# A change to a kernel

A Trainium2 kernel in raw Bass. Each change is traced through the code before it is run; then its result is given, and at the end why.

## The inputs

From the reference program:

~~~python
kernel_name = 'mk_hybrid_d1_jaxref_r8_7be352'
~~~

The reference program's inputs, by name, type and shape:

~~~text
L0_attn_a_x: float32 [2, 512, 256]
L0_attn_a_qkv: float32 [256, 768]
L0_attn_a_o_proj: float32 [256, 256]
L0_attn_a_gamma: float32 [256]
L0_attn_a_beta: float32 [256]
L0_attn_b_D_param: float32 [256]
L0_attn_b_log_dt: float32 [256]
L0_attn_b_A_real_log: float32 [256, 8]
L0_attn_b_A_imag: float32 [256, 8]
L0_attn_b_C_re: float32 [256, 8]
L0_attn_b_C_im: float32 [256, 8]
L0_ffn_gate_w: float32 [256, 768]
L0_ffn_up_w: float32 [256, 768]
L0_ffn_down_w: float32 [768, 256]
L0_ffn_gate_scale: float32 [768]
L0_ffn_up_scale: float32 [768]
L0_ffn_down_scale: float32 [256]
~~~

## The kernel

This version passes the check below. Parts that the changes do not touch are left out, as marked.

~~~python
from contextlib import ExitStack
import numpy as np
import concourse.bass as bass
from concourse import mybir
F32 = mybir.dt.float32
F16 = mybir.dt.float16
BF16 = mybir.dt.bfloat16
U32 = mybir.dt.uint32
I32 = mybir.dt.int32
ALU = mybir.AluOpType
ACT = mybir.ActivationFunctionType
AX_X = mybir.AxisListType.X
P = 128
EPS = 1e-5
MASKED = -3.0e38
WARM_UP = 14
WARM_BETWEEN = 8
ROUND = 1.5 * 2.0**23
FP8_LARGEST = 464.0
LOG2E = float(np.float32(np.log2(np.e)))
LN2_HI = 0.693145751953125
LN2_LO = float(np.log(2.0) - LN2_HI)
TWO_PI = [6.28125, 0.0019340515136718750, float(2 * np.pi - 6.28125 - 0.0019340515136718750)]
PI_BELOW = float(np.nextafter(np.float32(np.pi), np.float32(0)))
def hybrid_layer(nc, x, qkv, o_proj, gamma, beta, d_param, log_dt, a_real_log, a_imag, c_re, c_im,
                 gate_w, up_w, down_w, gate_scale, up_scale, down_scale, out):
    B, S, H = x.shape
    KEY = qkv.shape[1] // 3
    I = gate_w.shape[1]
    N = a_imag.shape[1]
    T = S // P
    C = H // P
    M = I // P
    K = B * T
    HN = C * N
    assert KEY == H and C == 2 and T == 4 and B == 2 and H * 2 == 512
    ctx = ExitStack()
    with ctx:
        def sb(name, shape, dt=F32):
            return ctx.enter_context(nc.sbuf_tensor(name, shape, dt))
        def sem(name):
            return ctx.enter_context(nc.semaphore(name))
# ... lines 43 to 51 left out
        qkv_sb = sb("qkv_sb", [P, C, 3 * KEY])
        wo_sb = sb("wo_sb", [P, C, H])
        w_turned = sb("w_turned", [P, 3, C, H])
        wqk = sb("wqk", [P, C, H])
        wvo = sb("wvo", [P, C, H])
        xn_cols = sb("xn_cols", [P, B, C, S])
        g_cols = sb("g_cols", [P, B, C, S])
        v_rows = sb("v_rows", [P, B, T, H])
# ... lines 60 to 75 left out
        down_scale_all = sb("down_scale_all", [P, H])
        ident = sb("ident", [P, P])
        ident16 = sb("ident16", [P, P], BF16)
        ones = sb("ones", [P, P])
        ones16 = sb("ones16", [P, 2], BF16)
        mask = sb("mask", [P, P], BF16)
        neg_half = sb("neg_half", [P, K])
        pos_half = sb("pos_half", [P, M])
        param_rows = sb("param_rows", [4 * C, P])
        params = sb("params", [P, 4 * C])
        gammas, betas, log_dts, d_params = (params[:, C * n:C * n + C] for n in range(4))
        scale_rows = sb("scale_rows", [2 * M, P])
        scales = sb("scales", [P, 2 * M])
        gate_scales, up_scales = scales[:, 0:M], scales[:, M:2 * M]
        stats = sb("stats", [P, 4, K, 6])
        mean_var = sb("mean_var", [P, 4, K, 2])
        var_eps = sb("var_eps", [P, 5, K])
# ... lines 93 to 104 left out
        FUSED = 4
        fused = sb("fused", [P, FUSED, S])
        f_head = sb("f_head", [P, M, S], F16)
        f_tail = sb("f_tail", [P, M, S], F16)
        s4d_in = sb("s4d_in", [P, 4, HN])
        e_in = sb("e_in", [P, HN + C])
        s4d = sb("s4d", [P, 40, HN + C])
        two_k = sb("two_k", [P, HN + C], I32)
        taps = sb("taps", [P, 2, C])
        taps_all = sb("taps_all", [P, 2, H])
        x_lag = sb("x_lag", [P, T, H])
        psum = ctx.enter_context(nc.psum_tensor("psum", [P, 8, 512], F32))
        x_loaded = [sem(f"x_loaded{n}") for n in range(K // 2)]
        q_loaded, k_loaded, v_loaded, wo_loaded = sem("q_loaded"), sem("k_loaded"), sem("v_loaded"), sem("wo_loaded")
        params_loaded, scales_loaded = sem("params_loaded"), sem("scales_loaded")
        a_loaded, c_loaded = sem("a_loaded"), sem("c_loaded")
        angle_ready, omega_loaded = sem("angle_ready"), sem("omega_loaded")
        w_loaded = [sem("gate_loaded"), sem("up_loaded"), sem("down_loaded")]
        down_scale_loaded = sem("down_scale_loaded")
        taps_spread, taps_loaded, out_stored = sem("taps_spread"), sem("taps_loaded"), sem("out_stored")
        pool_step = sem("pool_step")
        ident_ready, consts_ready = sem("ident_ready"), sem("consts_ready")
        params_turned, params_ready = sem("params_turned"), sem("params_ready")
        scales_turned, scales_ready = sem("scales_turned"), sem("scales_ready")
        dve_step = sem("dve_step")
        stats_ready = [sem(f"stats_ready{n}") for n in range(4)]
        rstd_ready = [sem(f"rstd_ready{n}") for n in range(4)]
        shift_ready = [sem(f"shift_ready{n}") for n in range(4)]
        std_ready, z2_ready, mean_back = sem("std_ready"), sem("z2_ready"), sem("mean_back")
        z_ready, z_by_act, z_turned = sem("z_ready"), sem("z_by_act"), sem("z_turned")
        xn_by_act, xn_by_dve = sem("xn_by_act"), sem("xn_by_dve")
        w_turned_pe, w_turned_ready = sem("w_turned_pe"), sem("w_turned_ready")
        wqk_made, wvo_made, wqk_ready, wvo_ready = sem("wqk_made"), sem("wvo_made"), sem("wqk_ready"), sem("wvo_ready")
        g_made, g_by_act, g_by_dve = sem("g_made"), sem("g_by_act"), sem("g_by_dve")
        v_made, v_by_act, v_by_dve = sem("v_made"), sem("v_by_act"), sem("v_by_dve")
# ... lines 140 to 153 left out
        f_tail_by_pool, f_tail_by_dve = sem("f_tail_by_pool"), sem("f_tail_by_dve")
        down_made, down_read = sem("down_made"), sem("down_read")
        x2_ready, x3_ready, lag_ready, x4_by_pool, x4_by_dve = sem("x2_ready"), sem("x3_ready"), sem("lag_ready"), sem("x4_by_pool"), sem("x4_by_dve")
        tanh_in, tanh_out, trig_in, trig_out, magnitude_ready, taps_ready = sem("tanh_in"), sem("tanh_out"), sem("trig_in"), sem("trig_out"), sem("magnitude_ready"), sem("taps_ready")
        POOL_TAILS = [(1, 3, 4), (1, 2, 4), (1, 2, 4), (1, 3, 4)]
        DVE_TAILS = [tuple(m for m in range(M) if m not in tiles) for tiles in POOL_TAILS]
        BANK_WT, BANK_WQK, BANK_WVO, BANK_PARAMS, BANK_SCALES, BANK_NORMS = [4, 5, 3], 2, 3, 7, 4, 5
        BANK_Z = [[0, 1], [4, 5]]
        BANK_G = [[6, 7], [0, 1]]
        BANK_V = [[2, 3], [4, 5]]
        BANK_S, BANK_PT, BANK_O = [6, 7], [2, 3], [0, 1]
        raws = (gate_raw, up_raw, down_raw)
        I_ALL = slice(0, C * I)
        def flat(tensor):
            return tensor[:].rearrange("p c n -> p (c n)")
        lifted = (flat(x2)[:, I_ALL], flat(scaled_down)[:, I_ALL], flat(down_raw))
        BANK_H, BANK_GATE, BANK_UP, BANK_DOWN = [4, 5], [6, 2], [7, 3], [0, 1]
# ... lines 171 to 175 left out
        def _(sp):
            def load_x(n):
                sp.dma_start(x_in[:, 2 * n:2 * n + 2, :], x_tiles[:, 2 * n:2 * n + 2, :]).then_inc(x_loaded[n], 16)
            def load_chunks(to, array, loaded):
                sp.dma_start(to, array.rearrange("(c p) n -> p c n", p=P)).then_inc(loaded, 16)
            def load_rows(to, vectors, loaded):
                at = 0
                for vector in vectors:
                    n = vector.shape[0] // P
                    sp.dma_start(to[at:at + n, :], vector.rearrange("(m p) -> m p", p=P)).then_inc(loaded, 16)
                    at += n
            load_x(0)
            load_chunks(qkv_sb[:, :, 0:KEY], qkv[:, 0:KEY], q_loaded)
            load_x(1)
            load_chunks(qkv_sb[:, :, KEY:2 * KEY], qkv[:, KEY:2 * KEY], k_loaded)
            load_rows(param_rows, (gamma, beta, log_dt, d_param), params_loaded)
            load_chunks(qkv_sb[:, :, 2 * KEY:], qkv[:, 2 * KEY:], v_loaded)
            load_x(2)
            load_x(3)
            load_chunks(wo_sb[:], o_proj, wo_loaded)
            load_rows(scale_rows, (gate_scale, up_scale), scales_loaded)
            load_chunks(gate_raw[:], gate_w, w_loaded[0])
            load_chunks(up_raw[:], up_w, w_loaded[1])
            load_chunks(down_raw[:], down_w, w_loaded[2])
            sp.dma_start(down_scale_all[:], down_scale.partition_broadcast(P)).then_inc(down_scale_loaded, 16)
            def store(tiles):
                sp.dma_start(out_tiles[:, tiles, :], x4[:, tiles, :]).then_inc(out_stored, 16)
            for k in (0, 2):
                sp.wait_ge(x4_by_pool, k + 2)
                store(slice(k, k + 2))
            for t in (0, 2):
                sp.wait_ge(x4_by_pool, T + t // 2 + 1)
                sp.wait_ge(x4_by_dve, t // 2 + 1)
                store(slice(T + t, T + t + 2))
            sp.wait_ge(out_stored, 16 * (K // 2))
        @block.gpsimd
        def _(pool):
            count = [0]
            def step(ins):
                count[0] += 1
                ins.then_inc(pool_step, 1)
                pool.wait_ge(pool_step, count[0])
            step(pool.memset(ident[:], 0.0))
            pool.affine_select(out=ident[:], in_=ident[:], compare_op=ALU.not_equal, fill=1.0, base=0,
                               pattern=[[-1, P]], channel_multiplier=1).then_inc(ident_ready, 1)
            step(pool.memset(neg_half[:], -0.5))
            def load_s4d(n, array, loaded):
                pool.dma_start(s4d_in[:, n, :].rearrange("p (c n) -> p c n", c=C),
                               array.rearrange("(c p) n -> p c n", p=P)).then_inc(loaded, 16)
            def inverse_std(n, k, count=1, twice=False, negative_mean=False, with_std=False):
                pool.wait_ge(stats_ready[n], k + count)
# ... lines 227 to 242 left out
            def mark(ins):
                count[0] += 1
                ins.then_inc(pool_step, 1)
            def settle():
                pool.wait_ge(pool_step, count[0])
            at = lambda n: s4d[:, n, 0:HN]
            omega, cr, ci, decay = s4d_in[:, 1, :], s4d_in[:, 2, :], s4d_in[:, 3, :], at(7)
            def product(n, left, right, op=ALU.mult):
                mark(pool.tensor_tensor(at(n), left, right, op))
            def taps_begin():
# ... lines 253 to 293 left out
            def taps_end():
                parts = [s4d[:, n, 0:HN].rearrange("p (c n) -> p c n", c=C) for n in (33, 37)]
                width = N
                while width > 1:
                    width //= 2
                    for part in parts:
                        mark(pool.tensor_tensor(part[:, :, 0:width], part[:, :, 0:width], part[:, :, width:2 * width], ALU.add))
                    settle()
                mark(pool.tensor_scalar(s4d[:, 38, 0:C], parts[0][:, :, 0], 2.0, 1.0, ALU.mult, ALU.mult))
                settle()
                pool.tensor_tensor(taps[:, 0, :], s4d[:, 38, 0:C], d_params, ALU.add)
                pool.tensor_scalar(taps[:, 1, :], parts[1][:, :, 0], 2.0, 1.0, ALU.mult, ALU.mult).then_inc(taps_ready, 1)
            def constants():
                load_s4d(2, c_re, c_loaded)
                load_s4d(3, c_im, c_loaded)
                pool.memset(pos_half[:], 0.5)
                pool.memset(ones16[:], 1.0)
                pool.memset(ones[:], 1.0)
                step(pool.memset(mask[:], 0.0))
                pool.affine_select(out=mask[:], in_=mask[:], compare_op=ALU.is_ge, fill=MASKED, base=0,
                                   pattern=[[-1, P]], channel_multiplier=1)
                pool.tensor_copy(ident16[:], ident[:]).then_inc(consts_ready, 1)
            def x_plus_scales():
                step(pool.tensor_scalar(var_eps[:, 4, :], mean_var[:, 0, :, 1], EPS, 1.0, ALU.add, ALU.mult))
                step(pool.tensor_tensor(rstd[:, 4, :], var_eps[:, 4, :], neg_half[:], ALU.pow))
                pool.tensor_scalar(one_rstd[:], rstd[:, 4, :], 1.0, 1.0, ALU.add, ALU.mult)
                step(pool.tensor_tensor(mean_rstd[:, 0, :], mean_var[:, 0, :, 0], rstd[:, 4, :], ALU.mult))
                pool.tensor_scalar(neg_x_plus[:], mean_rstd[:, 0, :], -1.0, 1.0, ALU.mult,
                                   ALU.mult).then_inc(x_plus_scales_ready, 1)
            pieces = [slice(S * n, S * n + S) for n in range(C * I // S)]
            def round_weight(w, rounded, ready):
                pool.wait_ge(grid_ready, w + 1)
                for part in pieces:
                    mark(pool.tensor_tensor(lifted[w][:, part], flat(raws[w])[:, part], grid[w][:, part], ALU.add))
                settle()
                for part in pieces:
                    last = pool.tensor_tensor(flat(rounded)[:, part], lifted[w][:, part], grid[w][:, part], ALU.subtract)
                last.then_inc(ready, 1)
            def angle_squares():
                pool.wait_ge(trig_in, 1)
                mark(pool.tensor_tensor(at(27), decay, decay, ALU.mult))
                mark(pool.tensor_tensor(at(28), omega, omega, ALU.mult))
                pool.wait_ge(trig_out, 1)
                pool.tensor_scalar(at(15), at(10), -1.0, 1.0, ALU.mult, ALU.add)
                mark(pool.tensor_scalar(at(14), at(10), 2.0, 1.0, ALU.mult, ALU.mult))
                settle()
                pool.tensor_tensor(at(28), at(27), at(28), ALU.add).then_inc(angle_ready, 1)
# ... lines 341 to 363 left out
            def tail(n, m):
                pool.wait_ge(f_head_ready, M * n + m + 1)
                pool.tensor_tensor(f_tail[:, m, :], fused[:, m % FUSED, :], f_head[:, m, :],
                                   ALU.subtract).then_inc(f_tail_by_pool, 1)
            def residual(n, new, old, tiles, ready):
                for k in tiles:
                    pool.wait_ge(down_read, K * n + k + 1)
                    pool.tensor_tensor(new[:, k, :], scaled_down[:, k, :], old[:, k, :], ALU.add).then_inc(ready, 1)
            def lag_tap(t):
                pool.wait_ge(taps_loaded, 1)
                pool.wait_ge(z2_ready, t + 1)
                pool.tensor_tensor(x_lag[:, t, :], normed[:, t, :], taps_all[:, 1, :], ALU.mult).then_inc(lag_ready, 1)
# ... lines 376 to 398 left out
        @block.scalar
        def _(act):
            def turned(w):
                act.wait_ge(w_turned_pe, w + 1)
                act.activation(w_turned[:, w, :, :].rearrange("p c n -> p (c n)"), psum[:, BANK_WT[w], :],
                               ACT.Copy).then_inc(w_turned_ready, 1)
            def xn_chunk(b):
                act.wait_ge(params_ready, 1)
                act.wait_ge(z_turned, C * b + 1)
                act.activation(xn_cols[:, b, 0, :], psum[:, BANK_Z[b][0], :], ACT.Identity, scale=gammas[:, 0:1],
                               bias=betas[:, 0:1]).then_inc(xn_by_act, 1)
            def g_part(b):
                act.wait_ge(g_made, C * b + 1)
                act.activation(g_cols[:, b, 0, :], psum[:, BANK_G[b][0], :], ACT.Copy,
                               scale=float(KEY) ** -0.5).then_inc(g_by_act, 1)
            def v_part(b):
                act.wait_ge(v_made, 2 * b + 1)
                act.activation(v_rows[:, b, 0:2, :].rearrange("p t n -> p (t n)"), psum[:, BANK_V[b][0], :],
                               ACT.Copy).then_inc(v_by_act, 1)
            act.dma_start(e_in[:, 0:HN].rearrange("p (c n) -> p c n", c=C),
                          a_real_log.rearrange("(c p) n -> p c n", p=P)).then_inc(a_loaded, 16)
            with nc.allow_non_contiguous_dma(reason="256 time steps, one per partition"):
                act.dma_start(e_in[:, HN:HN + C], log_dt.rearrange("(c p) -> p c", p=P)).then_inc(a_loaded, 16)
            act.dma_start(s4d_in[:, 1, :].rearrange("p (c n) -> p c n", c=C),
                          a_imag.rearrange("(c p) n -> p c n", p=P)).then_inc(omega_loaded, 16)
            turned(0)
            turned(1)
            act.wait_ge(tanh_in, 1)
            act.activation(s4d[:, 3, :], s4d[:, 2, :], ACT.Tanh, scale=0.5).then_inc(tanh_out, 1)
            act.wait_ge(wqk_made, 1)
            act.activation(wqk[:].rearrange("p c n -> p (c n)"), psum[:, BANK_WQK, :], ACT.Copy).then_inc(wqk_ready, 1)
            xn_chunk(0)
            turned(2)
            for k in range(T, K):
                act.wait_ge(shift_ready[0], k - T + 1)
                act.activation(normed[:, k, :], x_in[:, k, :], ACT.Identity, scale=rstd[:, 0, k:k + 1],
                               bias=neg_mean_rstd[:, 0, k:k + 1]).then_inc(z_by_act, 1)
            g_part(0)
            act.wait_ge(wvo_made, 1)
            act.activation(wvo[:].rearrange("p c n -> p (c n)"), psum[:, BANK_WVO, :], ACT.Copy).then_inc(wvo_ready, 1)
            xn_chunk(1)
            act.wait_ge(trig_in, 1)
            act.activation(s4d[:, 10, 0:HN], s4d[:, 8, 0:HN], ACT.Tanh, scale=0.5)
            act.activation(s4d[:, 11, 0:HN], s4d[:, 9, 0:HN], ACT.Sin)
            act.activation(s4d[:, 12, 0:HN], s4d[:, 9, 0:HN], ACT.Sin, scale=0.5).then_inc(trig_out, 1)
            v_part(0)
            act.wait_ge(scales_turned, 1)
            act.activation(scales[:], psum[:, BANK_SCALES, 0:2 * M], ACT.Copy).then_inc(scales_ready, 1)
            def square_weights(w):
                act.wait_ge(w_loaded[w], 16)
                act.activation(square[w][:], flat(raws[w]), ACT.Square).then_inc(squares_ready, 1)
            def add_norm(k):
                act.wait_ge(x_plus_scales_ready, 1)
                act.activation(x_plus[:, k, :], x_in[:, k, :], ACT.Identity, scale=one_rstd[:, k:k + 1],
                               bias=neg_x_plus[:, k:k + 1]).then_inc(x_plus_ready, 1)
            def normalise(n, k, source):
                t = k % T
                act.wait_ge(shift_ready[n], k + 1)
                act.activation(h_rows[:, k % T, :], source[:, k, :], ACT.Identity, scale=rstd[:, n, k:k + 1],
                               bias=neg_mean_rstd[:, n, k:k + 1]).then_inc(h_ready[t // 2], 1)
            def exp_scores(k):
                W = P * (k % T + 1)
                act.wait_ge(max_ready, k + 1)
                if k >= 2:
                    act.wait_ge(probs_turned, k - 1)
                act.activation(probs[:, k % 2, 0:W], psum[:, BANK_S[k % 2], 0:W], ACT.Exp,
                               bias=neg_max[:, k:k + 1], accum_out=row_sum[:, k:k + 1]).then_inc(probs_ready, 1)
            def copy_probs(k):
                W = P * (k % T + 1)
                act.wait_ge(probs_turned, k + 1)
                if k >= 2:
                    act.wait_ge(attn_made, k - 1)
                act.activation(probs_cols[:, k % 2, 0:W], psum[:, BANK_PT[k % 2], 0:W],
                               ACT.Copy).then_inc(probs_cols_ready, 1)
            def copy_h(n):
                for c in range(C):
                    act.wait_ge(h_turned, C * n + c + 1)
                    act.activation(h_head[:, c, :], psum[:, BANK_H[c], :], ACT.Copy).then_inc(h_head_ready, 1)
            square_weights(0)
            exp_scores(0)
# ... lines 479 to 496 left out
            def gate(n, m):
                act.wait_ge(gate_made, M * n + m + 1)
                act.activation(gated[:, m % 2, :], psum[:, BANK_GATE[m % 2], :], ACT.Silu,
                               scale=gate_scales[:, m:m + 1]).then_inc(gated_ready, 1)
            def head(n, m):
                act.wait_ge(fused_ready, M * n + m + 1)
                act.activation(f_head[:, m, :], fused[:, m % FUSED, :], ACT.Copy).then_inc(f_head_ready, 1)
            def copy_taps():
                act.wait_ge(taps_spread, 1)
                act.activation(taps_all[:].rearrange("p k h -> p (k h)"), psum[:, BANK_DOWN[1], :],
                               ACT.Copy).then_inc(taps_loaded, 1)
            def z_rows(k):
                act.wait_ge(shift_ready[2], k + 1)
                act.activation(normed[:, k, :], x2[:, k, :], ACT.Identity, scale=rstd[:, 2, k:k + 1],
                               bias=neg_mean_rstd[:, 2, k:k + 1]).then_inc(z2_ready, 1)
            def put_mean_back(k):
                act.activation(x3[:, k, :], x3[:, k, :], ACT.Identity, scale=1.0,
                               bias=mean_var[:, 2, k, 0:1]).then_inc(mean_back, 1)
            for n in range(2 * B):
# ... lines 516 to 555 left out
                head(n, 5)
        @block.vector
        def _(dve):
            count = [0]
            def step(ins):
                count[0] += 1
                ins.then_inc(dve_step, 1)
                dve.wait_ge(dve_step, count[0])
            def mark(ins):
                count[0] += 1
                ins.then_inc(dve_step, 1)
            def settle():
                dve.wait_ge(dve_step, count[0])
            def tile_stats(n, tiles, source):
                for k in tiles:
                    mark(dve.bn_stats(stats[:, n, k, :], source[:, k, :]))
                settle()
                for k in tiles:
                    dve.bn_aggr(mean_var[:, n, k, :], stats[:, n, k, :]).then_inc(stats_ready[n], 1)
            def normalise(tiles):
                for k in tiles:
                    dve.wait_ge(rstd_ready[0], k + 1)
                    dve.tensor_scalar(normed[:, k, :], x_in[:, k, :], mean_var[:, 0, k, 0:1], rstd[:, 0, k:k + 1],
                                      ALU.subtract, ALU.mult).then_inc(z_ready, 1)
            def first_stats(k):
                dve.wait_ge(x_loaded[k // 2], 16)
                tile_stats(0, [k, k + 1], x_in)
            def xn_chunk(b):
                dve.wait_ge(params_ready, 1)
                dve.wait_ge(z_turned, C * b + 2)
                dve.tensor_scalar(xn_cols[:, b, 1, :], psum[:, BANK_Z[b][1], :], gammas[:, 1:2], betas[:, 1:2],
                                  ALU.mult, ALU.add).then_inc(xn_by_dve, 1)
            def g_chunk(b):
                dve.wait_ge(g_made, C * b + 2)
                dve.tensor_scalar(g_cols[:, b, 1, :], psum[:, BANK_G[b][1], :], float(KEY) ** -0.5, None,
                                  ALU.mult).then_inc(g_by_dve, 1)
            def v_half(b):
                dve.wait_ge(v_made, 2 * b + 2)
                dve.tensor_copy(v_rows[:, b, 2:4, :].rearrange("p t n -> p (t n)"),
                                psum[:, BANK_V[b][1], :]).then_inc(v_by_dve, 1)
            W2 = HN + C
            st = lambda n, w=HN: s4d[:, n, 0:w]
            def exp_reduce():
                dve.wait_ge(a_loaded, 32)
                step(dve.tensor_scalar(st(0, W2), e_in[:], LOG2E, ROUND, ALU.mult, ALU.add))
                step(dve.tensor_scalar(st(0, W2), st(0, W2), -ROUND, None, ALU.add))
                step(dve.scalar_tensor_tensor(out=st(1, W2), in0=st(0, W2), scalar=-LN2_HI, in1=e_in[:], op0=ALU.mult, op1=ALU.add))
                step(dve.scalar_tensor_tensor(out=st(2, W2), in0=st(0, W2), scalar=-LN2_LO, in1=st(1, W2), op0=ALU.mult, op1=ALU.add))
                step(dve.tensor_scalar(st(4, W2), st(0, W2), -127.0, 128.0, ALU.max, ALU.min))
                dve.tensor_scalar(two_k[:], st(4, W2), 127.0, 2.0**23, ALU.add, ALU.mult).then_inc(tanh_in, 1)
            def exp_finish():
                dve.wait_ge(tanh_in, 1)
                dve.wait_ge(tanh_out, 1)
                step(dve.tensor_scalar(st(4, W2), st(3, W2), -1.0, 1.0, ALU.mult, ALU.add))
                step(dve.reciprocal(st(5, W2), st(4, W2)))
                step(dve.scalar_tensor_tensor(out=st(6, W2), in0=st(3, W2), scalar=1.0, in1=st(5, W2), op0=ALU.add, op1=ALU.mult))
                step(dve.tensor_tensor(st(7, W2), st(6, W2), two_k[:].bitcast(F32), ALU.mult))
            def exp_times_dt():
                dve.wait_ge(omega_loaded, 16)
                for c in range(C):
                    dt = s4d[:, 7, HN + c:HN + c + 1]
                    cs = slice(N * c, N * c + N)
                    dve.tensor_scalar(s4d[:, 8, cs], s4d[:, 7, cs], dt, -1.0, ALU.mult, ALU.mult)
                    mark(dve.tensor_scalar(s4d[:, 13, cs], s4d_in[:, 1, cs], dt, None, ALU.mult))
                settle()
            def reduce_angle():
                step(dve.tensor_scalar(st(14), st(13), 1.0 / (2.0 * np.pi), ROUND, ALU.mult, ALU.add))
                step(dve.tensor_scalar(st(14), st(14), -ROUND, None, ALU.add))
                for part in TWO_PI:
                    step(dve.scalar_tensor_tensor(out=st(13), in0=st(14), scalar=-part, in1=st(13), op0=ALU.mult, op1=ALU.add))
                dve.tensor_scalar(st(9), st(13), -PI_BELOW, PI_BELOW, ALU.max, ALU.min).then_inc(trig_in, 1)
            def magnitude():
                dve.wait_ge(angle_ready, 1)
                dve.reciprocal(st(16), st(15))
                dve.reciprocal(st(29), st(28)).then_inc(magnitude_ready, 1)
            def weight_grid(w):
                dve.wait_ge(w_loaded[w], 16)
                step(dve.tensor_scalar(grid[w][:].bitcast(U32), flat(raws[w]).bitcast(U32), 0x7F800000, None, ALU.bitwise_and))
                dve.tensor_scalar(grid[w][:], grid[w][:], 2.0**-6, 1.5 * 2.0**20, ALU.max, ALU.mult).then_inc(grid_ready, 1)
            halves = [slice(M * H // 2 * n, M * H // 2 * (n + 1)) for n in range(2)]
            def lift_down():
                dve.wait_ge(grid_ready, 3)
                for part in halves:
                    mark(dve.tensor_tensor(flat(down_raw)[:, part], flat(down_raw)[:, part], grid[2][:, part], ALU.add))
            def lower_down():
                settle()
                for part in halves:
                    last = dve.tensor_tensor(flat(down_q)[:, part], flat(down_raw)[:, part], grid[2][:, part], ALU.subtract)
                last.then_inc(down_rounded, 1)
            def largest_weight(w):
                rounded = (gate16, up16, down_q)[w]
                mark(dve.tensor_reduce(largest[:, w:w + 1], flat(rounded), AX_X, ALU.max, apply_absolute_value=True))
            def mark_beyond():
                settle()
                step(dve.tensor_reduce(largest[:, 3:4], largest[:, 0:3], AX_X, ALU.max))
                dve.tensor_scalar(beyond[:, 0:1], largest[:, 3:4], FP8_LARGEST, None, ALU.is_gt).then_inc(beyond_ready, 1)
# ... lines 652 to 659 left out
            def read_norms():
                dve.wait_ge(norms_made, 1)
                mark(dve.tensor_scalar(bound[:, 0, :], psum[:, BANK_NORMS, 0:M], 2.26, 5e-4, ALU.mult, ALU.add))
                dve.tensor_scalar(bound[:, 1, :], psum[:, BANK_NORMS, M:2 * M], 2.26, 5e-4, ALU.mult,
                                  ALU.add).then_inc(norms_read, 1)
# ... lines 665 to 674 left out
            def fit_powers():
                dve.wait_ge(bound_ready, 1)
                step(dve.tensor_scalar(bound[:, 5, :].bitcast(U32), bound[:, 4, :].bitcast(U32), 0x7F800000, None, ALU.bitwise_and))
                step(dve.tensor_scalar(bound[:, 6, :], bound[:, 5, :], 2.0**-80, 2.0**-14, ALU.max, ALU.mult))
                step(dve.reciprocal(bound[:, 7, :], bound[:, 6, :]))
                dve.tensor_tensor(up_scales_fit[:], up_scales, bound[:, 7, :], ALU.mult).then_inc(fit_ready, 1)
            def h_tails(n):
                for c in range(C):
                    dve.wait_ge(h_head_ready, C * n + c + 1)
                    dve.tensor_tensor(h_tail[:, c, :], psum[:, BANK_H[c], :], h_head[:, c, :],
                                      ALU.subtract).then_inc(h_tail_ready, 1)
            def row_max(k):
                dve.wait_ge(scores_made, k + 1)
                dve.tensor_reduce(neg_max[:, k:k + 1], psum[:, BANK_S[k % 2], 0:P * (k % T + 1)], AX_X, ALU.max,
                                  negate=True).then_inc(max_ready, 1)
            def attention_out(k):
# ... lines 691 to 693 left out
                dve.wait_ge(x_plus_ready, k + 1)
                dve.scalar_tensor_tensor(out=x1[:, k, :], in0=psum[:, BANK_O[k % 2], 0:H], scalar=inv_sum[:, k:k + 1],
                                         in1=x_plus[:, k, :], op0=ALU.mult, op1=ALU.add).then_inc(x1_ready, 1)
                dve.wait_ge(x1_ready, k + 1)
                tile_stats(1, [k], x1)
            first_stats(0)
            normalise((0, 1))
            first_stats(2)
            exp_reduce()
            normalise((2, 3))
            dve.wait_ge(params_turned, 1)
            dve.tensor_copy(params[:], psum[:, BANK_PARAMS, 0:4 * C]).then_inc(params_ready, 1)
            exp_finish()
            xn_chunk(0)
            first_stats(T)
            first_stats(T + 2)
            exp_times_dt()
            reduce_angle()
            weight_grid(0)
            g_chunk(0)
            weight_grid(1)
            xn_chunk(1)
            weight_grid(2)
            lift_down()
            row_max(0)
            v_half(0)
            lower_down()
            g_chunk(1)
# ... lines 722 to 738 left out
            def ffn_scale(j):
                k, t = j % K, j % T
                dve.wait_ge(down_made, j // 2 + 1)
                dve.tensor_tensor(scaled_down[:, k, :], psum[:, BANK_DOWN[t // 2], H * (t % 2):H * (t % 2) + H],
                                  down_scale_all[:], ALU.mult).then_inc(down_read, 1)
            def x2_stats(tiles):
                dve.wait_ge(x2_ready, tiles[-1] + 1)
                tile_stats(2, tiles, x2)
            def x3_stats(tiles):
                dve.wait_ge(x3_ready, tiles[-1] + 1)
                tile_stats(3, tiles, x3)
# ... lines 750 to 775 left out
            def tail(n, m):
                dve.wait_ge(f_head_ready, M * n + m + 1)
                dve.tensor_tensor(f_tail[:, m, :], fused[:, m % FUSED, :], f_head[:, m, :],
                                  ALU.subtract).then_inc(f_tail_by_dve, 1)
            for n in range(2 * B):
# ... lines 781 to 807 left out
                for m in range(M):
                    if n == 0 or m > 0:
                        fuse(n, m)
                    if n == 3 and m == 1:
                        tail(n, 0)
                    if m in DVE_TAILS[n] and (n == 0 or m > 0):
                        tail(n, m)
                    if n == 0 and m == 1:
                        dve.wait_ge(gate_up_ready, 2)
                        largest_weight(1)
                    if n == 0 and m == 3:
                        dve.wait_ge(down_rounded, 1)
                        largest_weight(2)
                if n == 0:
                    mark_beyond()
            def add_x3(t):
                k = T + t
                dve.wait_ge(down_read, K + k + 1)
                dve.scalar_tensor_tensor(out=x4[:, k, :], in0=scaled_down[:, k, :], scalar=mean_var[:, 2, k, 0:1],
                                         in1=x3[:, k, :], op0=ALU.add, op1=ALU.add).then_inc(x4_by_dve, 1)
# ... lines 828 to 832 left out
        def _(pe):
            def column(bank, start, width):
                return psum[:, bank, start:start + width]
            pe.wait_ge(ident_ready, 1)
            def warm_up(times):
                for n in range(times):
                    pe.transpose(column(BANK_NORMS, 0, P), ident[:], ident[:])
            warm_up(WARM_UP)
            def turn_w(w, loaded):
                pe.wait_ge(loaded, 16)
                for kc in range(C):
                    for c in range(C):
                        last = pe.transpose(column(BANK_WT[w], kc * H + c * P, P),
                                            qkv_sb[:, c, w * KEY + kc * P:w * KEY + kc * P + P], ident[:])
                last.then_inc(w_turned_pe, 1)
            def fold(bank, left, right):
                for c in range(C):
                    for kc in range(C):
                        last = pe.matmul(column(bank, c * H, H), w_turned[:, left, kc, c * P:c * P + P], right(kc),
                                         start=(kc == 0), stop=(kc == C - 1))
                return last
            def turn_z(b, tiles=range(T)):
                for t in tiles:
                    pe.wait_ge(z_by_act if b else z_ready, t + 1)
                    for c in range(C):
                        turned = pe.transpose(column(BANK_Z[b][c], t * P, P), normed[:, T * b + t, c * P:c * P + P], ident[:])
                        if t == T - 1:
                            turned.then_inc(z_turned, 1)
            def make_g(b):
                pe.wait_ge(xn_by_act, b + 1)
                pe.wait_ge(xn_by_dve, b + 1)
                for j in range(C):
                    for c in range(C):
                        last = pe.matmul(column(BANK_G[b][j], 0, S), wqk[:, c, j * P:j * P + P], xn_cols[:, b, c, :],
                                         start=(c == 0), stop=(c == C - 1))
                    last.then_inc(g_made, 1)
            def make_v(b):
                for t in range(T):
                    for c in range(C):
                        last = pe.matmul(column(BANK_V[b][t // 2], H * (t % 2), H), xn_cols[:, b, c, t * P:t * P + P],
                                         wvo[:, c, :], start=(c == 0), stop=(c == C - 1))
                    if t % 2:
                        last.then_inc(v_made, 1)
            turn_w(0, q_loaded)
            warm_up(WARM_BETWEEN)
            turn_w(1, k_loaded)
            pe.wait_ge(params_loaded, 64)
            pe.transpose(column(BANK_PARAMS, 0, 4 * C), param_rows[:], ident[0:4 * C, 0:4 * C]).then_inc(params_turned, 1)
            turn_z(0, (0, 1))
            pe.wait_ge(w_turned_ready, 2)
            fold(BANK_WQK, 0, lambda kc: w_turned[:, 1, kc, :]).then_inc(wqk_made, 1)
            turn_z(0, (2, 3))
            turn_w(2, v_loaded)
            pe.wait_ge(wqk_ready, 1)
            pe.wait_ge(params_ready, 1)
            make_g(0)
            pe.wait_ge(w_turned_ready, 3)
            pe.wait_ge(wo_loaded, 16)
            fold(BANK_WVO, 2, lambda kc: wo_sb[:, kc, :]).then_inc(wvo_made, 1)
            def scores(k):
                b, i = tile_of[k]
                if k == 0:
                    pe.wait_ge(consts_ready, 1)
                    pe.wait_ge(g_by_act, 1)
                    pe.wait_ge(g_by_dve, 1)
                if k == T:
                    pe.wait_ge(g_by_act, 2)
                    pe.wait_ge(g_by_dve, 2)
                if k >= 2:
                    pe.wait_ge(probs_ready, k - 1)
                W = P * (i + 1)
                for j in range(C):
                    pe.matmul(column(BANK_S[k % 2], 0, W), g_cols[:, b, j, i * P:i * P + P], xn_cols[:, b, j, 0:W],
                              start=(j == 0), stop=(j == C - 1))
                pe.matmul(column(BANK_S[k % 2], i * P, P), ident16[:], mask[:], start=False, stop=True,
                          skip_group_check=True).then_inc(scores_made, 1)
            def turn_probs(k):
                pe.wait_ge(probs_ready, k + 1)
                if k == 0:
                    pe.wait_ge(v_by_act, 1)
                    pe.wait_ge(v_by_dve, 1)
                if k >= 2:
                    pe.wait_ge(probs_cols_ready, k - 1)
                for t in range(k % T + 1):
                    last = pe.transpose(column(BANK_PT[k % 2], t * P, P), probs[:, k % 2, t * P:t * P + P], ident[:])
                last.then_inc(probs_turned, 1)
            def attend(k):
                b, i = tile_of[k]
# ... lines 921 to 926 left out
                for t in range(i + 1):
                    last = pe.matmul(column(BANK_O[k % 2], 0, H), probs_cols[:, k % 2, t * P:t * P + P],
                                     v_rows[:, b, t, :], start=(t == 0), stop=(t == i))
                last.then_inc(attn_made, 1)
            def channel_norms():
                pe.wait_ge(squares_ready, 2)
                pe.wait_ge(v_by_dve, 2)
                for w in range(2):
                    for m in range(M):
                        for c in range(C):
                            last = pe.matmul(column(BANK_NORMS, M * w + m, 1), square[w][:, c * I + m * P:c * I + m * P + P],
                                             ones16[:, 0:1], start=(c == 0), stop=(c == C - 1))
                last.then_inc(norms_made, 1)
            def turn_h(n, half, first=False):
                pe.wait_ge(h_ready[half], n * 2 + 2)
                if not first:
                    pe.wait_ge(h_tail_ready, n * C)
                for c in range(C):
                    for t in (2 * half, 2 * half + 1):
                        last = pe.transpose(column(BANK_H[c], t * P, P), h_rows[:, t, c * P:c * P + P], ident[:])
                    if half == 1:
                        last.then_inc(h_turned, 1)
            turn_z(1)
            pe.wait_ge(wvo_ready, 1)
            make_v(0)
            scores(0)
            pe.wait_ge(scales_loaded, 32)
            pe.wait_ge(xn_by_act, 2)
            pe.transpose(column(BANK_SCALES, 0, 2 * M), scale_rows[:], ident[0:2 * M, 0:2 * M]).then_inc(scales_turned, 1)
            make_g(1)
            scores(1)
            turn_probs(0)
            pe.wait_ge(scales_ready, 1)
            make_v(1)
            for k in range(2, K):
                scores(k)
# ... lines 963 to 973 left out
            def gate_up(n, m):
                for w, banks, made, read in ((gate16, BANK_GATE, gate_made, gated_ready), (up16, BANK_UP, up_made, fused_ready)):
                    if m >= 2:
                        pe.wait_ge(read, n * M + (m - 1))
                    for part, ready in ((h_head, h_head_ready), (h_tail, h_tail_ready)):
                        for c in range(C):
                            if m == 0 and w is gate16:
                                pe.wait_ge(ready, n * C + (c + 1))
                            last = pe.matmul(column(banks[m % 2], 0, S), w[:, c, m * P:m * P + P], part[:, c, :],
                                             start=(part is h_head and c == 0), stop=(part is h_tail and c == C - 1))
                    last.then_inc(made, 1)
            def down(n, m):
                if m in POOL_TAILS[n]:
# ... lines 987 to 992 left out
                for t in range(T):
# ... lines 994 to 997 left out
                    if m == M - 1 and t % 2:
                        last.then_inc(down_made, 1)
            def spread_taps():
                pe.wait_ge(taps_ready, 1)
                pe.wait_ge(x1_ready, K)
                for k in range(2):
                    for c in range(C):
                        last = pe.matmul(column(BANK_DOWN[1], k * H + c * P, P), taps[:, k, c:c + 1].to_broadcast([P, P]),
                                         ident[:], start=True, stop=True)
                last.then_inc(taps_spread, 1)
            LAG = 3
            def ffn_pass(n):
# ... lines 1010 to 1030 left out
_INS = ['x', 'qkv', 'o_proj', 'gamma', 'beta', 'd_param', 'log_dt', 'a_real_log', 'a_imag', 'c_re', 'c_im',
        'gate_w', 'up_w', 'down_w', 'gate_scale', 'up_scale', 'down_scale']
def kernel(L0_attn_a_x, L0_attn_a_qkv, L0_attn_a_o_proj, L0_attn_a_gamma, L0_attn_a_beta, L0_attn_b_D_param,
# ... lines 1034 to 1042 left out
    for name, value in zip(_INS, given):
        array = np.ascontiguousarray(value)
        arrays[f"in_{name}"] = array
        aps.append(nc.dram_tensor(f"in_{name}", array.shape, mybir.dt.from_np(array.dtype), kind="ExternalInput").ap())
    out = nc.dram_tensor("out", arrays["in_x"].shape, F32, kind="ExternalOutput").ap()
# ... lines 1048 to 1051 left out
~~~

## The check

Each version is built for the chip and then run in the instruction-level simulator with its race detector on. The run must end, and the outputs must be finite and agree with the reference within bounds. A version can fail by a data race, a semaphore race, a deadlock, NaN or inf, wrong values, a read of memory that it has not written, or a refusal by the build. The simulator fills memory that was never written with NaN and refuses most reads of bytes that still belong to an earlier tile.

## Change 1, to the kernel above

~~~diff
--- before.py
+++ after.py
@@ -14,7 +14,7 @@
 EPS = 1e-5
 MASKED = -3.0e38
 WARM_UP = 14
-WARM_BETWEEN = 8
+WARM_BETWEEN = 4
 ROUND = 1.5 * 2.0**23
 FP8_LARGEST = 464.0
 LOG2E = float(np.float32(np.log2(np.e)))
@@ -81,9 +81,8 @@
         mask = sb("mask", [P, P], BF16)
         neg_half = sb("neg_half", [P, K])
         pos_half = sb("pos_half", [P, M])
-        param_rows = sb("param_rows", [4 * C, P])
-        params = sb("params", [P, 4 * C])
-        gammas, betas, log_dts, d_params = (params[:, C * n:C * n + C] for n in range(4))
+        params = sb("params", [P, 3 * C])
+        gammas, betas, d_params = (params[:, C * n:C * n + C] for n in range(3))
         scale_rows = sb("scale_rows", [2 * M, P])
         scales = sb("scales", [P, 2 * M])
         gate_scales, up_scales = scales[:, 0:M], scales[:, M:2 * M]
@@ -117,6 +116,7 @@
         x_loaded = [sem(f"x_loaded{n}") for n in range(K // 2)]
         q_loaded, k_loaded, v_loaded, wo_loaded = sem("q_loaded"), sem("k_loaded"), sem("v_loaded"), sem("wo_loaded")
         params_loaded, scales_loaded = sem("params_loaded"), sem("scales_loaded")
+        d_loaded = sem("d_loaded")
         a_loaded, c_loaded = sem("a_loaded"), sem("c_loaded")
         angle_ready, omega_loaded = sem("angle_ready"), sem("omega_loaded")
         w_loaded = [sem("gate_loaded"), sem("up_loaded"), sem("down_loaded")]
@@ -124,7 +124,6 @@
         taps_spread, taps_loaded, out_stored = sem("taps_spread"), sem("taps_loaded"), sem("out_stored")
         pool_step = sem("pool_step")
         ident_ready, consts_ready = sem("ident_ready"), sem("consts_ready")
-        params_turned, params_ready = sem("params_turned"), sem("params_ready")
         scales_turned, scales_ready = sem("scales_turned"), sem("scales_ready")
         dve_step = sem("dve_step")
         stats_ready = [sem(f"stats_ready{n}") for n in range(4)]
@@ -157,7 +156,8 @@
         tanh_in, tanh_out, trig_in, trig_out, magnitude_ready, taps_ready = sem("tanh_in"), sem("tanh_out"), sem("trig_in"), sem("trig_out"), sem("magnitude_ready"), sem("taps_ready")
         POOL_TAILS = [(1, 3, 4), (1, 2, 4), (1, 2, 4), (1, 3, 4)]
         DVE_TAILS = [tuple(m for m in range(M) if m not in tiles) for tiles in POOL_TAILS]
-        BANK_WT, BANK_WQK, BANK_WVO, BANK_PARAMS, BANK_SCALES, BANK_NORMS = [4, 5, 3], 2, 3, 7, 4, 5
+        BANK_WT, BANK_WQK, BANK_WVO, BANK_SCALES, BANK_NORMS = [4, 5, 3], [2, 7], 3, 4, 5
+        HALVES_S = (slice(0, S // 2), slice(S // 2, S))
         BANK_Z = [[0, 1], [4, 5]]
         BANK_G = [[6, 7], [0, 1]]
         BANK_V = [[2, 3], [4, 5]]
@@ -186,9 +186,8 @@
                     at += n
             load_x(0)
             load_chunks(qkv_sb[:, :, 0:KEY], qkv[:, 0:KEY], q_loaded)
+            load_chunks(qkv_sb[:, :, KEY:2 * KEY], qkv[:, KEY:2 * KEY], k_loaded)
             load_x(1)
-            load_chunks(qkv_sb[:, :, KEY:2 * KEY], qkv[:, KEY:2 * KEY], k_loaded)
-            load_rows(param_rows, (gamma, beta, log_dt, d_param), params_loaded)
             load_chunks(qkv_sb[:, :, 2 * KEY:], qkv[:, 2 * KEY:], v_loaded)
             load_x(2)
             load_x(3)
@@ -301,6 +300,7 @@
                     settle()
                 mark(pool.tensor_scalar(s4d[:, 38, 0:C], parts[0][:, :, 0], 2.0, 1.0, ALU.mult, ALU.mult))
                 settle()
+                pool.wait_ge(d_loaded, 16)
                 pool.tensor_tensor(taps[:, 0, :], s4d[:, 38, 0:C], d_params, ALU.add)
                 pool.tensor_scalar(taps[:, 1, :], parts[1][:, :, 0], 2.0, 1.0, ALU.mult, ALU.mult).then_inc(taps_ready, 1)
             def constants():
@@ -402,11 +402,14 @@
                 act.wait_ge(w_turned_pe, w + 1)
                 act.activation(w_turned[:, w, :, :].rearrange("p c n -> p (c n)"), psum[:, BANK_WT[w], :],
                                ACT.Copy).then_inc(w_turned_ready, 1)
-            def xn_chunk(b):
-                act.wait_ge(params_ready, 1)
-                act.wait_ge(z_turned, C * b + 1)
-                act.activation(xn_cols[:, b, 0, :], psum[:, BANK_Z[b][0], :], ACT.Identity, scale=gammas[:, 0:1],
+            def xn_chunk(b, cols, made):
+                act.wait_ge(params_loaded, 32)
+                act.wait_ge(z_turned, C * (made - 1) + 1)
+                act.activation(xn_cols[:, b, 0, cols], psum[:, BANK_Z[b][0], cols], ACT.Identity, scale=gammas[:, 0:1],
                                bias=betas[:, 0:1]).then_inc(xn_by_act, 1)
+            def load_columns(to, vector, loaded):
+                with nc.allow_non_contiguous_dma(reason="256 values, one per partition"):
+                    act.dma_start(to, vector.rearrange("(c p) -> p c", p=P)).then_inc(loaded, 16)
             def g_part(b):
                 act.wait_ge(g_made, C * b + 1)
                 act.activation(g_cols[:, b, 0, :], psum[:, BANK_G[b][0], :], ACT.Copy,
@@ -417,26 +420,30 @@
                                ACT.Copy).then_inc(v_by_act, 1)
             act.dma_start(e_in[:, 0:HN].rearrange("p (c n) -> p c n", c=C),
                           a_real_log.rearrange("(c p) n -> p c n", p=P)).then_inc(a_loaded, 16)
-            with nc.allow_non_contiguous_dma(reason="256 time steps, one per partition"):
-                act.dma_start(e_in[:, HN:HN + C], log_dt.rearrange("(c p) -> p c", p=P)).then_inc(a_loaded, 16)
+            load_columns(e_in[:, HN:HN + C], log_dt, a_loaded)
+            load_columns(gammas, gamma, params_loaded)
+            load_columns(betas, beta, params_loaded)
             act.dma_start(s4d_in[:, 1, :].rearrange("p (c n) -> p c n", c=C),
                           a_imag.rearrange("(c p) n -> p c n", p=P)).then_inc(omega_loaded, 16)
+            load_columns(d_params, d_param, d_loaded)
             turned(0)
             turned(1)
+            xn_chunk(0, HALVES_S[0], 1)
+            for c in range(C):
+                act.wait_ge(wqk_made, c + 1)
+                act.activation(wqk[:, c, :], psum[:, BANK_WQK[c], 0:H], ACT.Copy).then_inc(wqk_ready, 1)
             act.wait_ge(tanh_in, 1)
             act.activation(s4d[:, 3, :], s4d[:, 2, :], ACT.Tanh, scale=0.5).then_inc(tanh_out, 1)
-            act.wait_ge(wqk_made, 1)
-            act.activation(wqk[:].rearrange("p c n -> p (c n)"), psum[:, BANK_WQK, :], ACT.Copy).then_inc(wqk_ready, 1)
-            xn_chunk(0)
+            xn_chunk(0, HALVES_S[1], 2)
             turned(2)
             for k in range(T, K):
                 act.wait_ge(shift_ready[0], k - T + 1)
                 act.activation(normed[:, k, :], x_in[:, k, :], ACT.Identity, scale=rstd[:, 0, k:k + 1],
                                bias=neg_mean_rstd[:, 0, k:k + 1]).then_inc(z_by_act, 1)
             g_part(0)
-            act.wait_ge(wvo_made, 1)
+            act.wait_ge(wvo_made, 2)
             act.activation(wvo[:].rearrange("p c n -> p (c n)"), psum[:, BANK_WVO, :], ACT.Copy).then_inc(wvo_ready, 1)
-            xn_chunk(1)
+            xn_chunk(1, slice(0, S), 3)
             act.wait_ge(trig_in, 1)
             act.activation(s4d[:, 10, 0:HN], s4d[:, 8, 0:HN], ACT.Tanh, scale=0.5)
             act.activation(s4d[:, 11, 0:HN], s4d[:, 9, 0:HN], ACT.Sin)
@@ -580,10 +587,10 @@
             def first_stats(k):
                 dve.wait_ge(x_loaded[k // 2], 16)
                 tile_stats(0, [k, k + 1], x_in)
-            def xn_chunk(b):
-                dve.wait_ge(params_ready, 1)
-                dve.wait_ge(z_turned, C * b + 2)
-                dve.tensor_scalar(xn_cols[:, b, 1, :], psum[:, BANK_Z[b][1], :], gammas[:, 1:2], betas[:, 1:2],
+            def xn_chunk(b, cols, made):
+                dve.wait_ge(params_loaded, 32)
+                dve.wait_ge(z_turned, C * made)
+                dve.tensor_scalar(xn_cols[:, b, 1, cols], psum[:, BANK_Z[b][1], cols], gammas[:, 1:2], betas[:, 1:2],
                                   ALU.mult, ALU.add).then_inc(xn_by_dve, 1)
             def g_chunk(b):
                 dve.wait_ge(g_made, C * b + 2)
@@ -699,12 +706,11 @@
             first_stats(0)
             normalise((0, 1))
             first_stats(2)
+            xn_chunk(0, HALVES_S[0], 1)
             exp_reduce()
             normalise((2, 3))
-            dve.wait_ge(params_turned, 1)
-            dve.tensor_copy(params[:], psum[:, BANK_PARAMS, 0:4 * C]).then_inc(params_ready, 1)
             exp_finish()
-            xn_chunk(0)
+            xn_chunk(0, HALVES_S[1], 2)
             first_stats(T)
             first_stats(T + 2)
             exp_times_dt()
@@ -712,7 +718,7 @@
             weight_grid(0)
             g_chunk(0)
             weight_grid(1)
-            xn_chunk(1)
+            xn_chunk(1, slice(0, S), 3)
             weight_grid(2)
             lift_down()
             row_max(0)
@@ -836,7 +842,7 @@
             pe.wait_ge(ident_ready, 1)
             def warm_up(times):
                 for n in range(times):
-                    pe.transpose(column(BANK_NORMS, 0, P), ident[:], ident[:])
+                    pe.transpose(column(BANK_G[0][0], 0, P), ident[:], ident[:])
             warm_up(WARM_UP)
             def turn_w(w, loaded):
                 pe.wait_ge(loaded, 16)
@@ -845,27 +851,30 @@
                         last = pe.transpose(column(BANK_WT[w], kc * H + c * P, P),
                                             qkv_sb[:, c, w * KEY + kc * P:w * KEY + kc * P + P], ident[:])
                 last.then_inc(w_turned_pe, 1)
-            def fold(bank, left, right):
+            def fold(places, left, right, made):
                 for c in range(C):
                     for kc in range(C):
-                        last = pe.matmul(column(bank, c * H, H), w_turned[:, left, kc, c * P:c * P + P], right(kc),
+                        last = pe.matmul(column(*places[c], H), w_turned[:, left, kc, c * P:c * P + P], right(kc),
                                          start=(kc == 0), stop=(kc == C - 1))
-                return last
+                    last.then_inc(made, 1)
             def turn_z(b, tiles=range(T)):
                 for t in tiles:
                     pe.wait_ge(z_by_act if b else z_ready, t + 1)
                     for c in range(C):
                         turned = pe.transpose(column(BANK_Z[b][c], t * P, P), normed[:, T * b + t, c * P:c * P + P], ident[:])
-                        if t == T - 1:
+                        if t == T - 1 or (b == 0 and t == 1):
                             turned.then_inc(z_turned, 1)
-            def make_g(b):
-                pe.wait_ge(xn_by_act, b + 1)
-                pe.wait_ge(xn_by_dve, b + 1)
-                for j in range(C):
-                    for c in range(C):
-                        last = pe.matmul(column(BANK_G[b][j], 0, S), wqk[:, c, j * P:j * P + P], xn_cols[:, b, c, :],
-                                         start=(c == 0), stop=(c == C - 1))
+            def make_g(b, j, at=0, width=S):
+                for c in range(C):
+                    if b == 0:
+                        pe.wait_ge(wqk_ready, c + 1)
+                    last = pe.matmul(column(BANK_G[b][j], at, width), wqk[:, c, j * P:j * P + P],
+                                     xn_cols[:, b, c, at:at + width], start=(c == 0), stop=(c == C - 1))
+                if at + width == S:
                     last.then_inc(g_made, 1)
+            def columns_there(made):
+                pe.wait_ge(xn_by_act, made)
+                pe.wait_ge(xn_by_dve, made)
             def make_v(b):
                 for t in range(T):
                     for c in range(C):
@@ -874,21 +883,22 @@
                     if t % 2:
                         last.then_inc(v_made, 1)
             turn_w(0, q_loaded)
+            turn_w(1, k_loaded)
             warm_up(WARM_BETWEEN)
-            turn_w(1, k_loaded)
-            pe.wait_ge(params_loaded, 64)
-            pe.transpose(column(BANK_PARAMS, 0, 4 * C), param_rows[:], ident[0:4 * C, 0:4 * C]).then_inc(params_turned, 1)
             turn_z(0, (0, 1))
             pe.wait_ge(w_turned_ready, 2)
-            fold(BANK_WQK, 0, lambda kc: w_turned[:, 1, kc, :]).then_inc(wqk_made, 1)
+            fold([(bank, 0) for bank in BANK_WQK], 0, lambda kc: w_turned[:, 1, kc, :], wqk_made)
+            turn_w(2, v_loaded)
+            columns_there(1)
+            make_g(0, 0, 0, S // 2)
             turn_z(0, (2, 3))
-            turn_w(2, v_loaded)
-            pe.wait_ge(wqk_ready, 1)
-            pe.wait_ge(params_ready, 1)
-            make_g(0)
+            make_g(0, 1, 0, S // 2)
+            columns_there(2)
+            make_g(0, 0, S // 2, S // 2)
+            make_g(0, 1, S // 2, S // 2)
             pe.wait_ge(w_turned_ready, 3)
             pe.wait_ge(wo_loaded, 16)
-            fold(BANK_WVO, 2, lambda kc: wo_sb[:, kc, :]).then_inc(wvo_made, 1)
+            fold([(BANK_WVO, c * H) for c in range(C)], 2, lambda kc: wo_sb[:, kc, :], wvo_made)
             def scores(k):
                 b, i = tile_of[k]
                 if k == 0:
@@ -951,9 +961,11 @@
             make_v(0)
             scores(0)
             pe.wait_ge(scales_loaded, 32)
-            pe.wait_ge(xn_by_act, 2)
+            pe.wait_ge(xn_by_act, 3)
             pe.transpose(column(BANK_SCALES, 0, 2 * M), scale_rows[:], ident[0:2 * M, 0:2 * M]).then_inc(scales_turned, 1)
-            make_g(1)
+            columns_there(3)
+            make_g(1, 0)
+            make_g(1, 1)
             scores(1)
             turn_probs(0)
             pe.wait_ge(scales_ready, 1)
~~~

### Trace

1. Hunks in order.
 - `WARM_BETWEEN` goes 8 to 4.
 - `param_rows` goes; `params` becomes [128, 6], with `gammas`, `betas`, `d_params` in columns 0:2, 2:4, 4:6; `log_dts` goes.
 - `d_loaded` is added; `params_turned` and `params_ready` go.
 - `BANK_PARAMS` goes; `BANK_WQK` becomes `[2, 7]`; `HALVES_S` is added.
 - The SP queue loads k before x pair 1 and drops the parameter rows.
 - Pool waits on `d_loaded` in `taps_end`.
 - ACT: `xn_chunk` takes columns and a count; `load_columns` issues log_dt, gamma, beta and d_param; wqk is copied in two parts; the order moves; `wvo_made` is awaited at 2.
 - DVE: `xn_chunk` likewise, with its first half before `exp_reduce`; the params copy goes.
 - PE: warm-up goes to bank 6; `fold` takes places; `turn_z` marks t=1 for b=0; `make_g` works by half; `columns_there` is added; `xn_by_act` is awaited at 3.

2. Parameter loads. `load_columns(gammas, gamma, params_loaded)` writes params[:, 0:2] and the beta load writes 2:4, each +16. Both readers wait `params_loaded, 32`. The Trainium skill's DMA page warns that two DMAs sharing a semaphore can meet a partial count early; 32 is the full total of both, so no partial landing satisfies it. d_param has its own semaphore, so it cannot fill that count. `pool.wait_ge(d_loaded, 16)` stands directly before the only printed read of `d_params`. The same shape of transfer, 256 values to [128, 2], was used for log_dt under the same non-contiguous permission. `a_loaded` still reaches 32 and DVE waits for 32. All six params columns have a writer before a read.

3. Removed names. Printed lines hold no further `params_ready`, `params_turned`, `param_rows`, `BANK_PARAMS` or `log_dts`. Left-out lines in `taps_begin`, `inverse_std` and others are not shown and are not guessed at. Semaphores fall by one net, and SBUF use shrinks.

4. `z_turned` counts. For b=0, t=1 gives c=0 to 1 and c=1 to 2; t=3 gives 3 and 4; for b=1, t=3 gives 5 and 6. ACT waits C*(made-1)+1 = 1, 3, 5; DVE waits C*made = 2, 4, 6. Each matches the last transpose into its bank for that half. Matmuls complete in program order, so the t=0 transpose of that bank has also landed.

5. Do PE writes collide with half-reads in banks 0 and 1? ACT reads bank 0 columns 0:256 and DVE reads bank 1 columns 0:256 after the first pair. PE next writes those banks in `turn_z(0, (2, 3))`. Disjoint columns would not save a collision in the same bank. Before it stands `columns_there(1)`, which waits for `xn_by_act` 1 and `xn_by_dve` 1; both increments ride on the reading instructions. Closed. The second-half reads increment to 2, and PE's next write to banks 0 and 1 is `make_g(1, ...)`, after `columns_there(3)`.

6. Fold and wqk. `column(*places[c], H)` gives bank 2 columns 0:256 for c=0 and bank 7 columns 0:256 for c=1. Each c increments `wqk_made` after its kc=1 matmul, so ACT's waits 1 and 2 are right. ACT reads bank 2 while PE writes bank 7: different banks. ACT writes wqk[:, 0, :], then wqk[:, 1, :], as the old bank layout did.

7. `make_g` on bank 7. Could `make_g(0, 1, 0, 256)` overwrite the folded c=1 half before ACT copies it? `make_g(0, 0, ...)` precedes it and has waited `wqk_ready` 1 at c=0 and 2 at c=1. The second copy is therefore finished. While the c=0 matmul runs with only 1 reached, it writes bank 6 and reads wqk[:, 0, :], which that count covers. Bank 6 held only warm-up transposes, which nobody reads and which precede it on PE.

8. Accumulation groups by half. In bank 6 the first half runs c=0 with start and c=1 with stop and is complete. Later the second half starts in the same bank and clears the bits, but not the data. The two groups are not open together: PE finishes one before issuing the other in that bank. The read of columns 0:512 finds both halves' data. Bank 7 follows the same pattern.
 `g_made` increments only when at+width = 512: the first call with at=256 gives 1 for bank 6, the next gives 2 for bank 7. `g_part(0)` waits 1 and `g_chunk(0)` waits 2. For b=1 the default width gives 3 and 4, the expected C*b+1 and C*b+2.

9. Reads of `xn_cols`. The first-half matmuls read columns 0:256 after count 1 on both engines; the second-half ones follow `columns_there(2)`. `make_v(0)` and `scores(0)` come later on PE. `make_g(1)` reads b=1 after count 3.

10. Other bank reuse.
 - Bank 3: `turn_w(2)` writes it, ACT copies it, and the WVO fold waits `w_turned_ready, 3`. `wvo_made` reaches 2 and ACT now waits 2, so the whole bank is complete before its read.
 - Banks 2 and 3 for `make_v(0)`: the wqk copies are done and `wvo_ready` is awaited.
 - Banks 4 and 5 for `turn_z(1)`: the copies behind `w_turned_ready` 2 are done.
 - Bank 4 for scales: ACT's b=1 read is its third increment, and PE waits 3. Bank 5 for `make_v(1)`: DVE's third increment is covered by `columns_there(3)`.
 - Bank 7 for `scores(1)`: `scores(0)` already waited `g_by_dve, 1`.

11. Is there a cycle? DVE's early `xn_chunk` needs z_turned 2; PE needs q, k and z_ready 2 from `normalise((0, 1))`, which is earlier on DVE. ACT's `turned(0)` and `turned(1)` need only those PE transposes. PE's fold needs `w_turned_ready` 2, which ACT gives before its first `xn_chunk`. PE then waits v_loaded and both first chunks; `make_g` waits ACT's wqk copies, which now precede the `tanh_in` wait. DVE passes `exp_reduce` and `normalise((2, 3))`; ACT's Tanh gives `tanh_out`; DVE finishes `exp_finish`. PE's `turn_z(0, (2, 3))` needs z_ready 4, already on that path. ACT's second chunk needs 3, `turned(2)` needs w_turned_pe 3 issued earlier, and PE's `columns_there(2)` is then met. Tile 4 to 7 statistics follow on DVE, and ACT's normalisation loop feeds `turn_z(1)`. No printed wait depends on a later instruction of its own queue.

12. Weighing. No fault is found in the printed lines. The riskiest new access is PE's write of banks 0 and 1 by `turn_z(0, (2, 3))` beside the half-bank reads, and `columns_there(1)` closes it; next is bank 7 being both fold and G, closed by `pe.wait_ge(wqk_ready, c + 1)` at c=1. The remaining doubt is in left-out lines that might rely on orderings lost with `params_ready`. The forecast is a pass.

Verdict before the run: it passes the check (chance of passing: 90 in 100).

### Result

The version passed the check. It also gave the right result on a Trainium2 chip.

## Why change 1 passed

A near version failed with a data race:

~~~text
PsumBankConflict: PSUM bank conflict (core 0): Activation READ(psum) and the earlier PE WRITE(psum) both use PSUM bank 5, partitions 0-31, and nothing orders them: the earlier instruction is PE instruction #26 and engine Activation is only synchronized with PE instructions through #22.
Prior Instruction I-1169 :  PE Matmult out=[dt.float32@psum_set+2560:[[4096, 128], [1, 128]]] in=[dt.float32@ident_set:[[128, 128], [1, 128]], dt.float32@ident_set:[[128, 128], [1, 128]]] start_tensor_calc=True stop_tensor_calc=True is_transpose=True tile_size=(128, 128) tile_position=(0, 0) 
[cut]
~~~

From that version to this one:

~~~diff
--- before.py
+++ after.py
@@ -843,5 +843,5 @@
             def warm_up(times):
                 for n in range(times):
-                    pe.transpose(column(BANK_NORMS, 0, P), ident[:], ident[:])
+                    pe.transpose(column(BANK_G[0][0], 0, P), ident[:], ident[:])
             warm_up(WARM_UP)
             def turn_w(w, loaded):
~~~

The easiest place to break was the warm-up. The change moves `warm_up(WARM_BETWEEN)` from before `turn_w(1, k_loaded)` to after it. `BANK_WT` is `[4, 5, 3]`, so `turn_w(1)` leaves its result in bank 5, and ACT's `turned(1)` reads it after `w_turned_pe` 2. `BANK_NORMS` is also 5.

The near version still sends the warm-up there. PE counts 14 warm-ups, 4 transposes, 4 transposes: 22, as far as the message says Activation is synchronized. Instructions 23 to 26 are the four moved warm-ups, and #26 is the blamed write, identity by identity. The reader is cut off; likely it is `turned(1)`. The rule, in the message and the PSUM page, is that two engines may not touch one bank and quadrant unordered. The warm-up would also overwrite columns 0:128 of the turned weights (not run on a chip).

Here `pe.transpose(column(BANK_G[0][0], 0, P), ident[:], ident[:])` writes bank 6. No other engine reads bank 6 before `g_made`, and PE's own G matmuls follow in order and start fresh. In the kernel before the change the order protected bank 5: its warm-ups preceded `turn_w(1)`, whose completion ACT awaits.

The trace in hindsight. The forecast was right. Step 7 came nearest to the deciding place: "Bank 6 held only warm-up transposes, which nobody reads". That closes the new bank. Step 1 lists the bank change but not that the warm-up now follows `turn_w(1)`, so the collision with `turned(1)` in bank 5 was never posed; step 12 ranks banks 0, 1 and 7 as riskiest instead. The counts of `z_turned`, `wqk_made`, `g_made` and `xn_by_act` hold. The pass settles, for the check, step 3's and step 12's doubt about left-out lines using removed names or lost orderings, and the chip run gave the right result.

To carry over. When dummy PE transposes are moved past a real producer, compare their PSUM bank with the bank that another engine is about to read, and count which PE instructions that reader's semaphore covers.
